# A change to a kernel

A Trainium2 kernel in raw Bass. Each change is traced through the code before it is run; then its result is given, and at the end why.

## The inputs

The reference program's inputs, by name, type and shape:

~~~text
L0_attn_x: float32 [16, 512, 128]
L0_attn_qkv_w: float32 [128, 128]
L0_attn_temp: float32 [16, 1]
L0_attn_out_w: float32 [128, 128]
L0_attn_out_b: float32 [128]
L0_ffn_W1: float32 [4, 128, 512]
L0_ffn_b1: float32 [4, 512]
L0_ffn_W2: float32 [4, 512, 128]
L0_ffn_b2: float32 [4, 128]
L0_ffn_Wg: float32 [128, 4]
L0_ffn_bg: float32 [4]
L1_attn_w_qkv: float32 [128, 384]
L1_attn_w_proj: float32 [128, 128]
L1_attn_b_proj: float32 [128]
L1_ffn_expert_sel: float32 [32, 128]
L1_ffn_keys: float32 [32, 128, 64]
L1_ffn_values: float32 [32, 64, 128]
~~~

## The kernel

This version passes the check below. Parts that the changes do not touch are left out, as marked.

~~~python
from contextlib import ExitStack
import numpy as np
import concourse.bass as bass
from concourse import mybir
ALU = mybir.AluOpType
ACT = mybir.ActivationFunctionType
AXX = mybir.AxisListType.X
F32 = mybir.dt.float32
F32R = mybir.dt.float32r
BF16 = mybir.dt.bfloat16
FP16 = mybir.dt.float16
P = 128
D = 128
BATCH, SEQ = 16, 512
BLK = SEQ // P
TILES = BATCH
PAIRS = TILES // 2
HEADS, HD = 16, 8
# ... lines 19 to 27 left out
GROUPS, HPG = 4, 4
# ... lines 29 to 32 left out
AHEAD = 5
# ... lines 34 to 36 left out
HP = 2
def token_constants():
# ... lines 39 to 53 left out
    for j in range(HPG):
# ... lines 55 to 63 left out
    s = np.zeros((P, GROUPS, 4, P), np.float32)
    for g in range(GROUPS):
        for j in range(HPG):
            for d in range(HD):
                ch, r = (HPG * g + j) * HD + d, 32 * j + d
# ... lines 69 to 84 left out
def macaron(nc, x_in, w, const, out):
    whole = ExitStack()
    with whole:
# ... lines 88 to 91 left out
        ps = whole.enter_context(nc.psum_tensor("ps", [P, 8, 512], F32))
# ... lines 93 to 122 left out
        first = early_sb("first", [P, BLK])
# ... lines 124 to 129 left out
        temp_b = early_sb("temp_b", [P, HEADS])
        temp_ind = early_sb("temp_ind", [P, HEADS])
# ... lines 132 to 151 left out
        norm_ind = att0_sb("norm_ind", [P, HEADS])
        smax = att0_sb("smax", [P, BLK])
        sexp = att0_sb("sexp", [P, BLK, HEADS])
# ... lines 155 to 186 left out
        stack_sel = late_sb("stack_sel", [P, GROUPS, 4, P], F32R)
# ... lines 188 to 192 left out
        k_pad = late_sb("k_pad", [P, HEADS, SEQ], F32R)
        q_st = late_sb("q_st", [P, 2, SEQ], F32R)
        q_sh = late_sb("q_sh", [P, 2, SEQ], F32R)
        qmax = late_sb("qmax", [P, 2, HPG, BLK])
# ... lines 197 to 199 left out
        prob = late_sb("prob", [P, HP, BLK, SEQ])
# ... lines 201 to 203 left out
        v_parts = [late_sb(f"v_parts{b}", [P, BLK, HEADS, VC], BF16) for b in range(2)]
        o_sum = late_sb("o_sum", [P, HPG * BLK, HD])
        o_rcp = late_sb("o_rcp", [P, HPG * BLK])
# ... lines 207 to 214 left out
        def sig(ph, name):
            ph = KIND[ph]
            if (ph, name) not in signals:
                signals[ph, name] = sem(f"{name}_{ph}")
            return signals[ph, name]
# ... lines 220 to 256 left out
        def prob_hi(s):
            return prob[:, s].bitcast(BF16).rearrange("p b (n two) -> p b n two", two=2)[:, :, :, 1]
        def wide(bank, rows=P, dt=F32):
# ... lines 260 to 308 left out
        def _(pool):
# ... lines 310 to 342 left out
            for ph in (3, 4, 5):
# ... lines 344 to 349 left out
                else:
# ... lines 351 to 373 left out
                    def step4(t, p, h, more):
# ... lines 375 to 377 left out
                        pool.wait_ge(sig(4, "prob"), t * 2 * HEADS + 2 * h + 2)
                        s, kb = h % HP, slice(BLK - POOL_KB, BLK)
                        pool.tensor_tensor(prob_lo[:, s, kb], prob[:, s, kb], prob_hi(s)[:, kb],
# ... lines 381 to 389 left out
                    def body4(t, p, more):
                        for h in range(EARLY, HEADS):
# ... lines 392 to 398 left out
        def _(act):
# ... lines 400 to 480 left out
            def attention1():
                ph = 4
                one_row = small[:, 10:11]
                def queries(t, g, dst, name):
                    act.wait_ge(sig(ph, name), t * GROUPS + g + 1)
                    copy(dst, wide(MISC)).then_inc(sig(ph, name + "_sb"), 1)
                def key_pads(t, g):
                    act.wait_ge(sig(ph, "ks"), t * GROUPS + g + 1)
                    for j in range(HPG):
                        r = slice(32 * j, 32 * j + 32)
                        last = act.activation(k_pad[r, HPG * g + j, :], ps[r, MISC, :], ACT.Identity,
# ... lines 492 to 500 left out
                def exps(t, h):
                    s = h % HP
                    for half in range(2):
                        act.wait_ge(sig(ph, "st"), t * 2 * HEADS + 2 * h + half + 1)
                        b0 = PASS2 + 2 * half
                        act.activation(prob[:, s, 2 * half:2 * half + 2, :], ps[:, b0:b0 + 2, :], ACT.Exp,
                                       scale=SCALE).then_inc(sig(ph, "prob"), 1)
# ... lines 508 to 510 left out
                def step(t, p, h, more, before=None):
# ... lines 512 to 515 left out
                    if h == 1:
                        queries(t, 2, q_st[:, 0, :], "qs")
                        if before is not None:
                            project(before)
# ... lines 520 to 554 left out
                def body(t, p, more):
                    for h in range(EARLY, HEADS):
                        step(t, p, h, more)
                    if more:
                        for h in range(EARLY):
                            step(t + 1, 1 - p, h, True, before=t)
# ... lines 561 to 576 left out
        def _(dve):
# ... lines 578 to 642 left out
            once.step(dve.tensor_tensor(temp_ind[:], temp_b[:], small[:, 16:16 + HEADS], ALU.mult))
# ... lines 644 to 652 left out
            def ffn0(ph):
                rc = Chain(dve, sig(ph, "route_steps"), 8)
                ac = Chain(dve, sig(ph, "add_steps"), BLK * E0)
                def route(t, p):
# ... lines 657 to 670 left out
                    rc.step(dve.tensor_reduce(first[:], equal[:], AXX, ALU.max))
                    rc.settle()
                    rc.step(dve.tensor_tensor(logit[:], equal[:], first[:].unsqueeze(2).broadcast_to(bc),
# ... lines 674 to 795 left out
                over_tiles(dve, ph, head, body)
            def attention0():
                ph = 1
                hc = Chain(dve, sig(ph, "head_steps"), 7)
                bc_ = Chain(dve, sig(ph, "body_steps"), 8)
                def head(t, p):
                    normalise(ph, t, 0)
                    normalise(ph, t, 1)
                    x_low(ph, t, p)
                    hc.tile(t)
                    dve.wait_ge(sig(ph, "wsq"), t + 1)
                    hc.step(dve.tensor_scalar(inv2[:], norm2[:], 1e-24, None, ALU.max))
                    hc.settle()
                    hc.step(dve.reciprocal(inv2[:], inv2[:]))
                    hc.settle()
                    hc.step(dve.tensor_scalar(norm_ind[:], temp_ind[:], inv2[:], None, ALU.mult))
                    hc.settle()
                    dve.sem_inc(sig(ph, "norm_ind"), 1)
                    dve.wait_ge(sig(ph, "s"), t + 1)
                    s = ps[:, SC, 0:BLK * HEADS].rearrange("p (b h) -> p b h", h=HEADS)
                    bc = [P, BLK, HEADS]
                    hc.step(dve.tensor_reduce(smax[:], s, AXX, ALU.max))
                    hc.settle()
                    dve.tensor_tensor(sexp[:], s, smax[:].unsqueeze(2).broadcast_to(bc), ALU.subtract)\
                       .then_inc(sig(ph, "s_shift"), 1)
                    dve.wait_ge(sig(ph, "s_exp"), t + 1)
                    hc.step(dve.tensor_reduce(ssum[:], sexp[:], AXX, ALU.add))
                    hc.settle()
                    hc.step(dve.reciprocal(ssum[:], ssum[:]))
                    hc.settle()
                    hc.step(dve.tensor_tensor(pi[p][:, :, 0:HEADS], sexp[:],
                                              ssum[:].unsqueeze(2).broadcast_to(bc), ALU.mult))
                    hc.settle()
                    dve.sem_inc(sig(ph, "pi"), 1)
                def body(t, p, more):
                    bc_.tile(t)
                    dve.wait_ge(sig(ph, "pi_sum"), t + 1)
                    bc_.step(dve.tensor_tensor_reduce(out=prod[:], in0=wsq[p][:], in1=pi_rows[:], scale=1.0,
                                                      scalar=0.0, op0=ALU.mult, op1=ALU.add,
                                                      accum_out=dots[:, 0:1]))
                    bc_.step(dve.tensor_scalar(dots[:, 1:2], pi_sum[:], 1e-8, None, ALU.add))
                    bc_.settle()
                    bc_.step(dve.reciprocal(dots[:, 2:3], dots[:, 1:2]))
                    bc_.settle()
                    bc_.step(dve.tensor_scalar(dots[:, 3:4], dots[:, 0:1], dots[:, 2:3], 1.0,
                                               ALU.mult, ALU.add))
                    bc_.settle()
                    bc_.step(dve.reciprocal(dots[:, 0:1], dots[:, 3:4]))
                    bc_.settle()
                    bc_.step(dve.tensor_scalar(dots[:, 1:2], dots[:, 0:1], -1.0, None, ALU.mult))
                    bc_.settle()
                    dve.scalar_tensor_tensor(out=outT[:], in0=w32[p][:], scalar=dots[:, 1:2], in1=pi_rows[:],
                                             op0=ALU.mult, op1=ALU.mult).then_inc(sig(ph, "outT"), 1)
                    if more:
                        head(t + 1, 1 - p)
                    dve.wait_ge(sig(ph, "y"), t + 1)
                    bc_.step(dve.tensor_tensor(x_tile(ph, t), x_tile(ph, t), rows4(YA), ALU.add))
                    bc_.settle()
                    bc_.step(dve.tensor_tensor(x_tile(ph, t), x_tile(ph, t),
                                               out_b0[:].unsqueeze(1).broadcast_to([P, BLK, D]), ALU.add))
                    bc_.settle()
                    dve.sem_inc(sig(ph, "x_done"), 4)
                over_tiles(dve, ph, head, body)
            def attention1():
                ph = 4
                rp = Chain(dve, sig(ph, "rope_steps"), 6)
                oc = Chain(dve, sig(ph, "o_steps"), 3 * GROUPS)
                xc = Chain(dve, sig(ph, "x_steps"), 2)
                def rotary(t, p, i):
                    if i == 0:
                        rp.tile(t)
                    dve.wait_ge(sig(ph, "qk"), t * 4 + i + 1)
                    dve.tensor_tensor(rope[:, i % 2], wide(MISC), (cos_t, sin_t)[i % 2][:],
                                      ALU.mult).then_inc(sig(ph, "qk_read"), 1)
                    if i % 2:
                        dve.wait_ge(sig(ph, "qk_read"), t * 4 + i + 1)
                        rp.step(dve.tensor_tensor(rope[:, 2], rope[:, 0], rope[:, 1], ALU.add))
                        rp.settle()
                        rp.step(copy(qk_hl[p][:, i // 2, 0], rope[:, 2]))
                        rp.settle()
# ... lines 876 to 883 stand in the diff
                def minus_max(t, g):
                    dve.wait_ge(sig(ph, "qmax"), (t * GROUPS + g + 1) * 16)
                    to = shift[:, g % 2].rearrange("p b (j r) -> p b j r", r=32)[:, :, :, 3 * HD]
# ... lines 887 to 893 stand in the diff
                    if g == 0:
                        oc.tile(t)
                    dve.wait_ge(sig(ph, "pv"), (t * GROUPS + g + 1) * HPG)
                    o = ps[:, OB, 0:HPG * BLK * VC].rearrange("p (n c) -> p n c", c=VC)
                    oc.step(dve.tensor_reduce(o_sum[:], o[:, :, 0:3 * HD].rearrange("p n (k d) -> p n d k", k=3),
                                              AXX, ALU.add))
                    oc.step(dve.reciprocal(o_rcp[:], o[:, :, 3 * HD]))
                    oc.settle()
                    dve.sem_inc(sig(ph, "o_read"), 1)
                    to = o_all[:].rearrange("p b (h d) -> p h b d", d=HD)[:, HPG * g:HPG * g + HPG]
                    src = o_sum[:].rearrange("p (j b) d -> p j b d", j=HPG)
                    rcp = o_rcp[:].rearrange("p (j b) -> p j b", j=HPG)
                    for j in range(HPG):
                        last = dve.tensor_tensor(to[:, j], src[:, j],
                                                 rcp[:, j].unsqueeze(2).broadcast_to([P, BLK, HD]), ALU.mult)
                    oc.step(last)
                    oc.settle()
                    if g == GROUPS - 1:
                        dve.sem_inc(sig(ph, "o_all"), 1)
                def head(t, p):
                    normalise(ph, t, 0)
                    normalise(ph, t, 1)
                    x_low(ph, t, p)
                    for i in range(4):
                        rotary(t, p, i)
                    for h in range(AHEAD):
                        maxima(t, h // HPG, h % HPG)
                        if h == HPG - 1:
                            minus_max(t, 0)
                    for h in range(EARLY):
                        step(t, p, h, True)
                def add_projected(t):
                    xc.tile(t)
                    dve.wait_ge(sig(ph, "y"), t + 1)
                    xc.step(dve.tensor_tensor(x_tile(ph, t), x_tile(ph, t), rows4(MISC), ALU.add))
                    xc.settle()
                    xc.step(dve.tensor_tensor(x_tile(ph, t), x_tile(ph, t),
                                              out_b1[:].unsqueeze(1).broadcast_to([P, BLK, D]), ALU.add))
                    xc.settle()
                    dve.sem_inc(sig(ph, "x_done"), 4)
                def step(t, p, h, more, before=None):
                    n, q = t + 1, 1 - p
                    if h == 3 and more:
# ... lines 937 to 942 stand in the diff
                        low(before, HEADS - 1)
                    if h == 6 and more:
# ... lines 945 to 953 stand in the diff
                        output(before, GROUPS - 1)
                    if h == 2 and before is not None:
                        add_projected(before)
                    if ahead % HPG == HPG - 1 and (ahead < HEADS or more):
                        minus_max(t + ahead // HEADS, ahead % HEADS // HPG)
                    if h == 5 and more:
                        x_low(ph, n, q)
                    if h == 6 and more:
                        rotary(n, q, 1)
                    if h == 7 and more:
                        rotary(n, q, 2)
                def body(t, p, more):
                    for h in range(EARLY, HEADS):
                        step(t, p, h, more)
                    if more:
                        for h in range(EARLY):
                            step(t + 1, 1 - p, h, True, before=t)
                    else:
                        low(t, HEADS - 1)
                        output(t, GROUPS - 1)
                        add_projected(t)
                over_tiles(dve, ph, head, body)
            ffn0(0)
            unstage(3, (flat(sel_gate[:]),))
            unstage(4, (keys_hl[:, 0], keys_hl[:, 1]))
            unstage(5, (flat(vals_hl[:, 0]), flat(vals_hl[:, 1])))
            barrier(dve, 1)
            dve.wait_ge(sig(1, "zeroed"), 1)
            attention0()
            barrier(dve, 2)
            ffn0(2)
            barrier(dve, 3)
            ffn1(3)
            barrier(dve, 4)
            dve.wait_ge(sig(4, "tables"), 16 * 5)
            unstage(6, (flat(stack_sel[:]),))
            qk_stage = stage_l[1][:, 0:4 * P].rearrange("p (a b) -> p a b", a=4)
            dve.wait_ge(w_in, 16 * 8)
            once.step(copy(w_qk[:, :, 0], qk_stage))
            once.settle()
            once.step(sub(w_qk[:, :, 1], qk_stage, w_qk[:, :, 0].bitcast(F32)))
            once.step(copy(ident_r[:], ident[:]))
            once.settle()
            dve.sem_inc(sig(4, "weights"), 1)
            attention1()
            barrier(dve, 5)
            ffn1(5)
            barrier(dve, 6)
        @block.tensor
        def _(pe):
            def three(dst, w_hi, w_lo, x_hi, x_lo, start=True, stop=True):
                pe.matmul(dst, w_hi, x_hi, start=start, stop=False)
                pe.matmul(dst, w_hi, x_lo, start=False, stop=False)
                return pe.matmul(dst, w_lo, x_hi, start=False, stop=stop)
            def transpose_in(ph, t, bank):
                pe.wait_ge(sig(ph, "xn"), t + 1)
                for b in range(BLK):
                    last = pe.transpose(rows4(bank)[:, b], xn[:, b], ident[:])
                last.then_inc(sig(ph, "tr"), 1)
            def route(ph, t, weights, n):
                pe.wait_ge(sig(ph, "xnT"), t + 1)
                for b in range(BLK):
                    dst = ps[:, SM, b * E0:b * E0 + E0] if n == E0 else rows4(SM)[:, b, 0:n]
                    last = pe.matmul(dst, xnT[:, b * P:b * P + P], weights, start=True, stop=True)
                last.then_inc(sig(ph, "lg"), 1)
            def ffn0(ph):
                def hotT(t):
                    pe.wait_ge(sig(ph, "hot"), t + 1)
                    dst = wide(SM, dt=BF16)[0:3 * E0, 512:1024]
                    for b in range(BLK):
                        last = pe.transpose(dst[:, b * P:b * P + P], onehot[:, b], ident_b[:])
                    last.then_inc(sig(ph, "hotT"), 1)
                def mask(t, p, e):
                    if e == 0:
                        pe.wait_ge(sig(ph, "onehotT"), t + 1)
                    if e >= 2:
                        pe.wait_ge(sig(ph, "x_masked"), t * E0 + e - 1)
                    pe.matmul(wide(MASK + e % 2), sel_expert[:, e], onehotT[p][:], start=True, stop=True)\
                      .then_inc(sig(ph, "mask"), 1)
                def up(t, p, fb):
# ... lines 1034 to 1084 left out
            def ffn1(ph):
# ... lines 1086 to 1104 left out
                    if fb in POOL_FB:
                        pe.wait_ge(sig(ph, "lo_pool"), t * len(POOL_FB) + k)
                    else:
                        pe.wait_ge(sig(ph, "lo_dve"), t * (FB1 - len(POOL_FB)) + fb + 1 - k)
                    s = fb % 4
                    last = three(wide(Y1), vals_hl[:, 0, fb], vals_hl[:, 1, fb], m["hi"][:, s], m["lo"][:, s],
                                 start=(fb == 0), stop=(fb == FB1 - 1))
                    if fb == FB1 - 1:
                        last.then_inc(sig(ph, "y"), 1)
                def start(t, p):
                    pe.wait_ge(sig(ph, "x_lo"), t + 1)
                    pe.wait_ge(sig(ph, "gateT"), t + 1)
                def head(t, p):
                    transpose_in(ph, t, TR)
                    route(ph, t, router1[:], E1)
                    gateT(t, p)
                    start(t, p)
                def body(t, p, more):
                    n, q = t + 1, 1 - p
                    if not (isinstance(t, int) and t == FIRST[ph]):
                        start(t, p)
                    for fb in range(FB1 + LEAD):
                        if fb < FB1:
                            up(t, p, fb)
                        if fb >= LEAD:
                            down(t, fb - LEAD)
                        if more and fb == 4:
                            transpose_in(ph, n, TR)
                        if more and fb == 6:
                            route(ph, n, router1[:], E1)
                        if more and fb == 12:
                            gateT(n, q)
                    pe.wait_ge(sig(ph, "yT"), t + 1)
                    if more:
                        pe.wait_ge(sig(ph, "gateT"), n + 1)
                    for b in range(BLK):
                        last = pe.transpose(rows4(TR)[:, b], m["yT"][:, b * P:b * P + P], ident[:])
                    last.then_inc(sig(ph, "y_rows"), 1)
                over_tiles(pe, ph, head, body)
            def attention0():
                ph = 1
                def head(t, p):
                    transpose_in(ph, t, TR)
                    pe.wait_ge(sig(ph, "x_lo"), t + 1)
                    three(wide(WT), qkvT_hl[:, 0], qkvT_hl[:, 1], xnT_hl[p][:, 0], xnT_hl[p][:, 1])\
                        .then_inc(sig(ph, "w"), 1)
                    pe.wait_ge(sig(ph, "norm_ind"), t + 1)
                    for b in range(BLK):
                        last = pe.matmul(ps[:, SC, b * HEADS:b * HEADS + HEADS], wsq[p][:, b * P:b * P + P],
                                         norm_ind[:], start=True, stop=True)
                    last.then_inc(sig(ph, "s"), 1)
                def body(t, p, more):
                    pe.wait_ge(sig(ph, "pi"), t + 1)
                    for b in range(BLK):
                        last = pe.transpose(rows4(PT)[:, b], pi[p][:, b], ident[:])
                    last.then_inc(sig(ph, "piT"), 1)
                    pe.wait_ge(sig(ph, "piT_sb"), t + 1)
                    pe.matmul(wide(PR), head_rows[:], piT[:], start=True, stop=True)\
                      .then_inc(sig(ph, "pi_rows"), 1)
                    if more:
                        head(t + 1, 1 - p)
                    pe.wait_ge(sig(ph, "outT"), t + 1)
                    for b in range(BLK):
                        last = pe.matmul(rows4(YA)[:, b], outT[:, b * P:b * P + P], qkv_f[:, 1],
                                         start=True, stop=True)
                    last.then_inc(sig(ph, "y"), 1)
                over_tiles(pe, ph, head, body)
            def attention1():
                ph = 4
                def queries(t, g, p, name):
                    s = stack_sel[:, g]
                    pe.matmul(wide(MISC), s[:, 0], qk_hl[p][:, 0, 0], start=True, stop=False)
                    last = pe.matmul(wide(MISC), s[:, 1], qk_hl[p][:, 0, 1], start=False, stop=True)
                    if name == "qsh":
                        for b in range(BLK):
                            last = pe.matmul(rows4(MISC)[:, b], shift[:, g % 2, b], ident_r[:], start=False,
                                             stop=True, skip_group_check=True)
                    last.then_inc(sig(ph, name), 1)
                def keys(t, g, p):
                    s = stack_sel[:, g]
# ... lines 1185 to 1200 stand in the diff
                                         q_sh[:, (h // HPG) % 2], start=True, stop=True)
                        if b % 2:
                            last.then_inc(sig(ph, "st"), 1)
                def values(t, h, p):
                    pe.wait_ge(sig(ph, "lo_pool"), t * HEADS + h + 1)
                    pe.wait_ge(sig(ph, "lo_dve"), t * HEADS + h + 1)
                    g, s = h // HPG, h % HP
                    if h % HPG == 0 and g > 0:
                        pe.wait_ge(sig(ph, "o_read"), t * GROUPS + g)
                    if h == 0:
                        pe.wait_ge(sig(ph, "v_parts"), t + 1)
                    hi = prob_hi(s)
                    for qb in range(BLK):
                        o0 = ((h % HPG) * BLK + qb) * VC
                        dst = ps[:, OB, o0:o0 + VC]
                        c = slice(qb * P, qb * P + P)
                        for kb in range(BLK):
                            v = v_parts[p][:, kb, h]
                            pe.matmul(dst, hi[:, kb, c], v, start=(kb == 0), stop=False)
                            last = pe.matmul(dst, prob_lo[:, s, kb, c], v, start=False, stop=(kb == BLK - 1))
                    last.then_inc(sig(ph, "pv"), 1)
                def head_v(t, p):
                    pe.wait_ge(sig(ph, "x_hi"), t + 1)
                    for b in range(BLK):
                        last = pe.matmul(rows4(MISC)[:, b], xnT[:, b * P:b * P + P], w_v[:], start=True,
                                         stop=True)
                    last.then_inc(sig(ph, "v"), 1)
                def head_qk(t, p, i):
                    if i == 0:
                        pe.wait_ge(sig(ph, "x_lo"), t + 1)
                    three(wide(MISC), w_qk[:, i, 0], w_qk[:, i, 1], xnT_hl[p][:, 0], xnT_hl[p][:, 1])\
                        .then_inc(sig(ph, "qk"), 1)
                def bank_read(name, count):
                    pe.wait_ge(sig(ph, name), count)
                def attended(t):
                    pe.wait_ge(sig(ph, "o_all"), t + 1)
                    for b in range(BLK):
                        last = pe.transpose(rows4(MISC)[:, b], o_all[:, b], ident[:])
                    last.then_inc(sig(ph, "oT"), 1)
                def project(t):
                    pe.wait_ge(sig(ph, "oT_sb"), t + 1)
                    for b in range(BLK):
                        last = pe.matmul(rows4(MISC)[:, b], oT[:, b * P:b * P + P], w_o[:], start=True,
                                         stop=True)
                    last.then_inc(sig(ph, "y"), 1)
                def shifted(t, g, p):
                    pe.wait_ge(sig(ph, "shift"), t * GROUPS + g + 1)
                    queries(t, g, p, "qsh")
                def small_work(t, p, h, more, before):
                    n, q, g4 = t + 1, 1 - p, t * GROUPS
                    if h == 0:
                        bank_read("qsh_sb", g4 + 1)
                        keys(t, 2, p)
                    if h == 1:
                        bank_read("k_pad", g4 + 3)
                        queries(t, 2, p, "qs")
                    if h == 3:
                        bank_read("qs_sb", g4 + 3)
                        shifted(t, 1, p)
                    if h == 4:
                        bank_read("qsh_sb", g4 + 2)
                        keys(t, 3, p)
                    if h == 5:
                        if more:
                            bank_read("x_hi", n + 1)
                        else:
                            bank_read("k_pad", g4 + 4)
                        queries(t, 3, p, "qs")
                    if h == 6 and more:
                        bank_read("v32", n + 1)
                        head_qk(n, q, 0)
                    if h == 7:
                        if more:
                            bank_read("qk_read", n * 4 + 2)
                        else:
                            bank_read("qs_sb", g4 + 4)
                        shifted(t, 2, p)
                    if h == 8 and more:
                        bank_read("qk_read", n * 4 + 3)
                        head_qk(n, q, 3)
                    if h == 9 and more:
                        pe.wait_ge(sig(ph, "qk_hl"), 2 * n + 2)
                        keys(n, 0, q)
                    if h == 10 and more:
                        bank_read("k_pad", n * GROUPS + 1)
                        queries(n, 0, q, "qs")
                    if h == 11:
                        if more:
                            bank_read("qs_sb", n * GROUPS + 1)
                        else:
                            bank_read("qsh_sb", g4 + 3)
                        shifted(t, 3, p)
                    if h == 12 and more:
                        bank_read("qsh_sb", g4 + 4)
                        keys(n, 1, q)
                    if h == 13 and more:
                        bank_read("k_pad", n * GROUPS + 2)
                        queries(n, 1, q, "qs")
                    if h == 15 and more:
                        bank_read("qs_sb", n * GROUPS + 2)
                        shifted(n, 0, q)
                def late_work(t, p, h, more, before):
                    n, q, g4 = t + 1, 1 - p, t * GROUPS
                    if h == 1 and before is not None:
                        bank_read("qs_sb", g4 + 3)
                        attended(before)
                    if h == 2 and before is not None:
                        project(before)
                    if h == 4 and more:
                        bank_read("k_pad", g4 + 4)
                        transpose_in(ph, n, MISC)
                    if h == 5 and more:
                        bank_read("qs_sb", g4 + 4)
                        head_v(n, q)
                    if h == 6 and more:
                        bank_read("qk_read", n * 4 + 1)
                        head_qk(n, q, 1)
                    if h == 7 and more:
# ... lines 1319 to 1332 stand in the diff
                        values(before, HEADS - 1, 1 - p)
                    late_work(t, p, h, more, before)
                def head(t, p):
                    pe.wait_ge(sig(ph, "weights"), 1)
                    transpose_in(ph, t, MISC)
                    head_v(t, p)
                    bank_read("v32", t + 1)
                    head_qk(t, p, 0)
                    for i in range(1, 4):
                        bank_read("qk_read", t * 4 + i)
                        head_qk(t, p, i)
                    pe.wait_ge(sig(ph, "qk_hl"), 2 * t + 2)
                    for g in range(2):
                        if g == 1:
                            bank_read("qs_sb", t * GROUPS + 1)
                        keys(t, g, p)
                        bank_read("k_pad", t * GROUPS + g + 1)
                        queries(t, g, p, "qs")
                    bank_read("qs_sb", t * GROUPS + 2)
                    for h in range(AHEAD):
                        if h == HPG:
                            shifted(t, 0, p)
                        pass1(t, h // HPG, h % HPG)
                    pe.wait_ge(sig(ph, "qsh_sb"), t * GROUPS + 1)
                    for h in range(EARLY):
                        step(t, p, h, True)
                def body(t, p, more):
                    for h in range(EARLY, HEADS):
                        step(t, p, h, more)
                    if more:
                        for h in range(EARLY):
                            step(t + 1, 1 - p, h, True, before=t)
                    else:
                        values(t, HEADS - 1, p)
                        attended(t)
                        project(t)
                over_tiles(pe, ph, head, body)
            pe.wait_ge(consts, 16 * 16)
            pe.wait_ge(setup, 3)
            ffn0(0)
            barrier(pe, 1)
            attention0()
            barrier(pe, 2)
            ffn0(2)
            barrier(pe, 3)
            ffn1(3)
            barrier(pe, 4)
            attention1()
            barrier(pe, 5)
            ffn1(5)
            barrier(pe, 6)
def kernel(**inputs):
    import concourse.bacc as _bacc
    from concourse.bass_utils import run_bass_kernel_spmd as _run
    def a(name):
        return np.asarray(inputs[name])
    qkv = a("L1_attn_w_qkv").reshape(D, 3, HEADS, HD // 2, 2)
    swapped = qkv[..., ::-1]
    w_qk = np.stack([qkv[:, 0], swapped[:, 0], qkv[:, 1], swapped[:, 1]], axis=1).reshape(D, 4 * P)
    data = {
        "x": a("L0_attn_x"), "gate_w": a("L0_ffn_Wg"), "gate_b": a("L0_ffn_bg"),
        "b1": a("L0_ffn_b1"), "b2": a("L0_ffn_b2").reshape(1, E0 * D),
        "W1": a("L0_ffn_W1").transpose(1, 0, 2).reshape(D, E0 * FF0),
        "W2": a("L0_ffn_W2").reshape(E0, FB0, P, D).transpose(2, 1, 0, 3).reshape(P, FB0 * E0 * D),
        "qkv_wT": a("L0_attn_qkv_w").T, "out_wT": a("L0_attn_out_w").T,
        "out_b0": a("L0_attn_out_b"), "temp": a("L0_attn_temp").reshape(HEADS),
        "selT": a("L1_ffn_expert_sel").T,
        "keys": a("L1_ffn_keys").transpose(1, 0, 2).reshape(D, E1 * FF1),
        "values": a("L1_ffn_values").reshape(FB1, P, D).transpose(1, 0, 2).reshape(P, FB1 * D),
        "w_qk": w_qk, "w_v": qkv[:, 2].reshape(D, P), "w_o": a("L1_attn_w_proj"),
        "out_b1": a("L1_attn_b_proj"),
    }
    data.update({f"c_{k}": v for k, v in token_constants().items()})
    nc = _bacc.Bacc("TRN2", target_bir_lowering=False, num_devices=1)
    arrays, d = {}, {}
    for name, v in data.items():
        v = np.ascontiguousarray(v)
        arrays[f"in_{name}"] = v
        d[name] = nc.dram_tensor(f"in_{name}", v.shape, mybir.dt.from_np(v.dtype), kind="ExternalInput").ap()
    out = nc.dram_tensor("out_0", (BATCH, SEQ, D), F32, kind="ExternalOutput").ap()
    const = {k[2:]: v for k, v in d.items() if k.startswith("c_")}
    weights = dict(
# ... lines 1415 to 1425 left out
        staged_late=[(const["stack"], GROUPS * 4 * P), (d["w_qk"], 4 * P)],
# ... lines 1427 to 1430 left out
~~~

## The check

Each version is built for the chip and then run in the instruction-level simulator with its race detector on. The run must end, and the outputs must be finite and agree with the reference within bounds. A version can fail by a data race, a semaphore race, a deadlock, NaN or inf, wrong values, a read of memory that it has not written, or a refusal by the build. The simulator fills memory that was never written with NaN and refuses most reads of bytes that still belong to an earlier tile.

## Change 1, to the kernel above

~~~diff
--- before.py
+++ after.py
@@ -876,8 +876,8 @@
                         rp.step(sub(qk_hl[p][:, i // 2, 1], rope[:, 2], qk_hl[p][:, i // 2, 0].bitcast(F32)))
                         rp.settle()
                         dve.sem_inc(sig(ph, "qk_hl"), 1)
-                def maxima(t, g, j):
-                    for b in range(BLK):
+                def maxima(t, g, j, blocks=range(BLK)):
+                    for b in blocks:
                         dve.wait_ge(sig(ph, "s1"), (t * GROUPS + g) * 16 + 4 * j + b + 1)
                         dve.tensor_reduce(qmax[:, g % 2, j, b:b + 1], wide(PASS1 + b % 2), AXX,
                                           ALU.max).then_inc(sig(ph, "qmax"), 1)
@@ -887,7 +887,7 @@
                     dve.tensor_scalar(to, qmax[:, g % 2].rearrange("p j b -> p b j"), -1.0, None,
                                       ALU.mult).then_inc(sig(ph, "shift"), 1)
                 def low(t, h):
-                    dve.wait_ge(sig(ph, "prob"), t * 2 * HEADS + 2 * h + 2)
+                    dve.wait_ge(sig(ph, "prob"), t * 2 * HEADS + 2 * h + 1)
                     s, kb = h % HP, slice(0, BLK - POOL_KB)
                     sub(prob_lo[:, s, kb], prob[:, s, kb], prob_hi(s)[:, kb]).then_inc(sig(ph, "lo_dve"), 1)
                 def output(t, g):
@@ -937,6 +937,9 @@
                         normalise(ph, n, 0)
                     if h == 4 and more:
                         normalise(ph, n, 1)
+                    ahead = h + AHEAD
+                    if ahead < HEADS or more:
+                        maxima(t + ahead // HEADS, ahead % HEADS // HPG, ahead % HPG, (0, 1))
                     if h >= 1:
                         low(t, h - 1)
                     elif before is not None:
@@ -945,9 +948,8 @@
                         rotary(n, q, 0)
                     if h == 8 and more:
                         rotary(n, q, 3)
-                    ahead = h + AHEAD
                     if ahead < HEADS or more:
-                        maxima(t + ahead // HEADS, ahead % HEADS // HPG, ahead % HPG)
+                        maxima(t + ahead // HEADS, ahead % HEADS // HPG, ahead % HPG, (2, 3))
                     if h % HPG == 0 and h > 0:
                         output(t, h // HPG - 1)
                     if h == 0 and before is not None:
@@ -1185,16 +1187,18 @@
                     pe.matmul(wide(MISC), s[:, 2], qk_hl[p][:, 1, 0], start=True, stop=False)
                     pe.matmul(wide(MISC), s[:, 3], qk_hl[p][:, 1, 1], start=False, stop=True)\
                       .then_inc(sig(ph, "ks"), 1)
-                def pass1(t, g, j):
-                    for b in range(BLK):
-                        if 4 * j + b >= 2:
+                def pass1(t, g, j, blocks=range(BLK)):
+                    if j == 0 and 0 in blocks:
+                        pe.wait_ge(sig(ph, "qs_sb"), t * GROUPS + g + 1)
+                    for b in blocks:
+                        if not (isinstance(t, int) and t == g == 0 and 4 * j + b < 2):
                             pe.wait_ge(sig(ph, "qmax"), (t * GROUPS + g) * 16 + 4 * j + b - 1)
                         pe.matmul(wide(PASS1 + b % 2), q_st[:, g % 2, b * P:b * P + P], k_pad[:, HPG * g + j],
                                   start=True, stop=True).then_inc(sig(ph, "s1"), 1)
-                def pass2(t, h, first=False):
-                    if h % HPG == 0:
+                def pass2(t, h, half, first=False):
+                    if h % HPG == 0 and half == 0:
                         pe.wait_ge(sig(ph, "qsh_sb"), t * GROUPS + h // HPG + 1)
-                    for b in range(BLK):
+                    for b in (2 * half, 2 * half + 1):
                         if b % 2 == 0 and not first:
                             pe.wait_ge(sig(ph, "prob"), t * 2 * HEADS + 2 * h - 1 + b // 2)
                         last = pe.matmul(wide(PASS2 + b), k_pad[:, h, b * P:b * P + P],
@@ -1319,14 +1323,19 @@
                         bank_read("qsh_sb", g4 + 3)
                         head_qk(n, q, 2)
                 def step(t, p, h, more, before=None):
-                    pass2(t, h, first=(h == 0 and before is None))
+                    first = h == 0 and before is None
+                    ahead = h + AHEAD
+                    scores = ahead < HEADS or more
+                    t1, g, j = t + ahead // HEADS, ahead % HEADS // HPG, ahead % HPG
+                    if scores:
+                        pass1(t1, g, j, (0, 1))
+                    pass2(t, h, 0, first)
                     small_work(t, p, h, more, before)
-                    ahead = h + AHEAD
-                    if ahead < HEADS:
-                        pass1(t, ahead // HPG, ahead % HPG)
-                    elif more:
-                        ahead -= HEADS
-                        pass1(t + 1, ahead // HPG, ahead % HPG)
+                    if scores:
+                        pass1(t1, g, j, (2,))
+                    pass2(t, h, 1, first)
+                    if scores:
+                        pass1(t1, g, j, (3,))
                     if h > 0:
                         values(t, h - 1, p)
                     elif before is not None:
~~~

### Trace

1. Hunks in order.
 - DVE `maxima` gains `blocks`; it touches banks PASS1+b%2, `qmax`, and semaphores s1 and qmax.
 - DVE `low` now waits for prob at 32t+2h+1, formerly +2.
 - DVE `step` runs maxima (0,1) before `low` and `rotary` 0/3, and (2,3) after them.
 - PE `pass1` gains `blocks`, a qs_sb wait at j == 0, and a qmax wait on every block except the first two of tile 0 group 0.
 - PE `pass2` issues one half per call.
 - PE `step` becomes pass1(0,1), pass2 half 0, small_work, pass1(2), pass2 half 1, pass1(3), then values and late_work.

2. Do the maxima still cover each block once and in order? Step 0: ahead = 5, so g=1, j=1; blocks 0,1 wait s1 ≥ 64t+21, 22 and blocks 2,3 wait 23, 24. Step 11: ahead = 16, t+1, g=0, j=0; the waits are 64(t+1)+1 to 4. With `more` false, step 10 is last (ahead = 15), and PE's `scores` uses the same condition. Both heads call the functions with the default full range. The counts agree.

3. Do the PASS1 banks stay safe? The block with running index i writes bank i%2, last read as i-2, which needs qmax ≥ i-1. The wait is (t*4+g)*16+4j+b-1 = i-1. For i=0,1 at tile 0 it is skipped, and the banks have no earlier score there. For i=16 it waits 15, for i=17 it waits 16, for i=64 it waits 63. Group starts, which had no direct wait, now have one. DVE increments qmax in queue order, so the count identifies the reader.

4. Can PE and DVE block each other within a step? At step 6, PE issues blocks 0,1, which need the previous step's maxima. DVE reads them, runs low(5), then rotary(0) waits qk ≥ 4n+1. PE supplies this in small_work(6) by `head_qk(n, q, 0)`, ahead of pass1(2), and block 2 needs only maximum 0. At step 8 rotary(3) waits for `head_qk(n, q, 3)`, also in small_work and ahead of block 2. At step 0, low(before,15) precedes maxima (2,3) and needs an exp whose scores were issued in the previous step 15. output(before,3) waits for pv, but stands after maxima (2,3), so PE can reach values(before,15). No cycle shows between these two queues.

5. The new wait `pe.wait_ge(sig(ph, "qs_sb"), t * GROUPS + g + 1)` falls in steps 3, 7, 11, 15. Their queries were issued at steps 1, 5, 10, 13. The closest is step 11: Act must copy queries(n,0) without exps(11), as pass2(11) is not yet issued. The printed Act branch `if h == 1: queries(t, 2, q_st[:, 0, :], "qs")` shows same-step service. The branch for h=10 is left out; with service in step 10 it needs only exps(10), already issued by PE. In the heads, group 0 and group 1 queries precede their first pass1.

6. small_work now precedes pass2 half 1. Would Act be stuck in exps(h, half 1) while PE waits on Act? small_work(1) waits k_pad 4t+3 from keys issued in step 0; small_work(5) waits x_hi; small_work(6) waits v32. Each source is issued in the previous PE step, so service in that same Act step closes it. Service after exps of the following step would hang. The Act lines for these are left out; the printed h==1 branch, holding queries(2) and project(before) for work PE issues in that very step, agrees with the safe placement. DVE-fed waits close: small_work(3) needs shift from minus_max in DVE step 2, whose last maximum comes from PE step 2; small_work(7) needs qk_read 4n+2 from rotary(1) in DVE step 6.

7. Are the pass1 operands ready when read earlier? Group 2 begins at step 3, k_pad 4t+3 having been awaited at step 1. Group 3 begins at 7, k_pad 4t+4 awaited in late_work(4) or small_work(5). Next tile's group 0 begins at 11 after the k_pad wait at 10; group 1 at 15 after the one at 13. q_st is covered by step 5. Blocks are only two steps ahead of nothing else unwritten.

8. Could the later half of pass2, or later pass1 blocks, lose operands to a rewrite? Key pads rewrite heads 8–11 at step 0, 12–15 at 4, 0–3 at 9, 4–7 at 12. Pass2 then reads heads 0, 4, 9, 12; pass1 reads 5, 9, 14 and next tile's 1. All are disjoint. q_sh slot 0 is rewritten after step 7 and step 15, when pass2 uses slot 1; slot 1 after steps 3 and 11, when pass2 uses slot 0. q_st slot 0 after steps 1 and 10, when pass1 uses slot 1; slot 1 after steps 5 and 13, when pass1 uses slot 0 (ahead 10, and next tile's 2). These hold.

9. PASS2 banks: half 0 waits prob ≥ 32t+2h-1, the previous head's half 0; half 1 waits 32t+2h. `first` skips both at the very first head only. `last` is set at each odd b, so st still rises twice per head. qsh_sb is awaited at half 0 for h=0,4,8,12, ahead of half 1 in the same queue.

10. MISC: add_projected(before) reads it at DVE step 2, while shifted(t,1) writes it at PE step 3. That write waits shift ≥ 4t+2, and minus_max(t,1) follows add_projected in DVE step 2, after `xc.settle()`. The order is unchanged. Step 1's attended still waits qs_sb.

11. `low` at +1: which bytes are ready? Act half 0 writes `prob[:, s, 0:2, :]` and brings prob to 32t+2h+1; half 1 writes blocks 2,3. `low` reads `slice(0, BLK - POOL_KB)`. With POOL_KB at 2 or more it reads only half 0. With 1 it would read block 2 while Act may still be writing it, a data race. The value is left out, so the printed lines do not settle this. DVE at step h has also waited only on scores, which do not imply exps(h-1, half 1), so nothing else would cover block 2.

12. The write side of that early `low`: prob_lo slot s was last read by values(h-2), in PE step h-1. exps(h, 0) waits st from pass2(h, 0) in PE step h. The Trainium skill's TensorE page says matmuls start and complete in program order, so that st implies values(h-2) is finished. The same chain protects prob slot s from exps(h), since values(h-2) waited lo_dve and lo_pool. values itself reads all blocks of `hi`, and lo_pool is raised behind prob +2, which covers half 1. Closed.

13. No operand changes engine, memory, dtype or size, so the build has nothing new to refuse. The prob, st, s1 and qmax increments each come from one queue in order, so no wait can be met by a foreign increment.

14. Weighing: banks, counts and rewrites close by printed lines. The riskiest new access is DVE's read of prob after half 0, closed by `slice(0, BLK - POOL_KB)` only if Pool takes two blocks; a hang through Act's placement of copies comes next. Neither fault is shown by a printed line, and the half-by-half split fits a two-block share. The forecast is a pass, with a data race as the main alternative.

Verdict before the run: it passes the check (chance of passing: 80 in 100).

### Result

The version passed the check.

## Why change 1 passed

A near version failed with a data race:

~~~text
PsumBankConflict: PSUM bank conflict (core 0): PE WRITE(ps) and the earlier DVE READ(ps) both use PSUM bank 0, partitions 0-31, and nothing orders them: the earlier instruction is DVE instruction #3015 and engine PE is only synchronized with DVE instructions through #3014.
Prior Instruction I-4895 : DVE TensorReduce wait:S[s1_4]>=31 out=[dt.float32@qmax_set+30:[[32, 128], [1, 1]]] in=[dt.float32@ps_set:[[4096, 128], [1, 512]]] op=AluOpType.max axis=AxisListType.X  update:S[qmax_4]++1
[cut]
~~~

From that version to this one:

~~~diff
--- before.py
+++ after.py
@@ -1192,5 +1192,5 @@
                         pe.wait_ge(sig(ph, "qs_sb"), t * GROUPS + g + 1)
                     for b in blocks:
-                        if 4 * j + b >= 2:
+                        if not (isinstance(t, int) and t == g == 0 and 4 * j + b < 2):
                             pe.wait_ge(sig(ph, "qmax"), (t * GROUPS + g) * 16 + 4 * j + b - 1)
                         pe.matmul(wide(PASS1 + b % 2), q_st[:, g % 2, b * P:b * P + P], k_pad[:, HPG * g + j],
~~~

The weakest place is the start of a group. PE now issues `pass1(t1, g, j, (0, 1))` before `small_work`. In the earlier kernel the guard `if 4 * j + b >= 2:` also left a group's first two blocks without a qmax wait. There `small_work` came first, and at steps 3, 7, 11 and 15 its `shifted` waits on shift, which `minus_max` raises only after all 16 maxima of the previous group. The move takes that cover away.

The near version kept the old guard. Its message names a DVE read with `S[s1_4]>=31` and output `qmax_set+30`: group 1, j=3, b=2, index 30, bank `PASS1 + 0`. The next write of that bank is index 32, group 2's first block; the PE instruction is not named, so this pairing is likely. PE's last qmax wait, for index 31, is 30, which covers only the reader of index 29. Between the readers of index 29 and 30 DVE runs `low(t, 1)`, so #3014 is likely that `low`, which PE awaited through lo_dve in `values(t, 1)`; neither wait reaches #3015. The qs_sb wait concerns Act's copy and does not order PE after DVE.

The present guard makes index 32 wait for qmax 31, which the read of index 30 raises. The deciding rule is the message's, and the Trainium skill's PSUM page agrees: two engines on one bank and quadrant must be ordered.

On a chip. No chip run of this version is shown, and a pass in the simulator leaves that open.

The trace in hindsight. The forecast was right. Step 3 decided it: "For i=16 it waits 15" is correct, and it notes that group starts had no direct wait. It does not name the `shifted` wait in `small_work` that covered them earlier, and step 14 ranks the `low` read above this risk.

One statement is false. Step 11: "DVE at step h has also waited only on scores". At h = 3 and 4 `normalise` comes before `low`, and earlier steps also ran `rotary` and `output`, which wait on qk and pv.

Steps 5, 6 and 11 rested on left-out Act lines and on POOL_KB. The pass settles that, in the simulator, Act's placement does not hang and the early `low` does not race; the value of POOL_KB stays unprinted.

To carry over. When matmuls into a reused PSUM bank are moved ahead of other work on their queue, check whether a wait inside that work was what ordered them after the bank's last reader, especially for the first blocks of a group that a guard leaves without a wait of their own.
